# A change to a kernel

A Trainium2 kernel in raw Bass. Each change is traced through the code before it is run; then its result is given, and at the end why.

## The inputs

The reference program's inputs, by name, type and shape:

~~~text
dense_ctx: float32 [512, 16]
ids: int32 [512, 8]
tbl_0: float32 [1250, 1024]
tbl_1: float32 [1250, 1024]
tbl_2: float32 [1250, 1024]
tbl_3: float32 [1250, 1024]
tbl_4: float32 [1000, 1024]
tbl_5: float32 [12500, 1024]
tbl_6: float32 [1250, 1024]
tbl_7: float32 [1000, 1024]
W_top1: float32 [1040, 512]
b_top1: float32 [512]
W_top2: float32 [512, 256]
b_top2: float32 [256]
W_top3: float32 [256, 1]
L0_rec_Wn1: float32 [1024, 1024]
L0_rec_bn1: float32 [1024]
L0_rec_Wn2: float32 [1024, 1024]
L0_rec_bn2: float32 [1024]
L0_rec_Wa1: float32 [2048, 1024]
L0_rec_ba1: float32 [1024]
L0_rec_Wa2: float32 [1024, 1024]
L0_rec_ba2: float32 [1024]
L0_rec_Wo1: float32 [2048, 1024]
L0_rec_bo1: float32 [1024]
L0_rec_Wo2: float32 [1024, 1024]
L0_rec_bo2: float32 [1024]
L0_rec_not_idx: int32 [2]
L0_rec_and_pairs: int32 [2, 2]
L0_rec_or_pairs: int32 [1, 2]
~~~

## The kernel

This version passes the check below. Parts that the changes do not touch are left out, as marked.

~~~python
from contextlib import ExitStack
import concourse.bass as bass
from concourse import mybir
FP32 = mybir.dt.float32
FP32R = mybir.dt.float32r
INT32 = mybir.dt.int32
ALU = mybir.AluOpType
ACT = mybir.ActivationFunctionType
AX = mybir.AxisListType
P = 128
B = 512
F = 8
H = 1024
KT = H // P
Q = 4
QC = H // Q
GROUPS = B // 32
BT = B // P
D1, D2, DENSE = 512, 256, 16
DG = 32
TOP1_PIECES = D1 // P
SLOTS = 8
PAIR_SLOTS = SLOTS - 2
SLOT_BUF = [0, 1, 4, 5, 6, 7, 6, 7]
T0_BUF, T1_BUF = 0, 1
ROW_BUF, SETUP_BUF = 2, 7
V_BUF, Z_BUF, TOP_BUF, LAST_BUF = 4, 5, 6, 7
BN1, BN2, BA1, BO1, BA2, BO2, BT1, BT2, W3 = 0, 8, 16, 24, 32, 40, 48, 52, 54
COLS = 56
C_ROW4, C_ROW, C_FIELD, C_BUF = 0, 8, 16, 24
CONSTS = 32
I_TILE, I_PICK, I_GROUP = 0, BT * F, BT * F + SLOTS
INTS = I_GROUP + GROUPS * F
P1, P2, Q5, Q6, Q7, P4, Q3 = range(7)
BANK_A, BANK_B = 4, 0
IDLE_PRODUCTS = 28
def bank_of(m):
    return (m + 4) % 8
STAGE_ENTRY = [0, 7, 14]
BY_HALVES = 2
STAGE_HALVES = [1, 1, 2]
OZ, TOP = 28, 36
ENTRIES = 38
QUARTERS_OF = [4] * OZ + [8] * (TOP - OZ) + [4] * 2
FIRST = [sum(QUARTERS_OF[:e]) for e in range(ENTRIES + 1)]
QUARTERS = FIRST[ENTRIES]
PIECES = QUARTERS // 2 + 1
DENSE_K = 8 * KT + TOP1_PIECES
def half_batch(i):
    return slice(256 * i, 256 * i + 256)
def stage_of(e):
    return 0 if e < 7 else 1 if e < 14 else 2
def product_of(e):
    s = stage_of(e)
    return (e - STAGE_ENTRY[s]) // STAGE_HALVES[s]
def half_of(e):
    s = stage_of(e)
    return (e - STAGE_ENTRY[s]) % STAGE_HALVES[s]
def last_half(e):
    return half_of(e) == STAGE_HALVES[stage_of(e)] - 1
def entry_of(s, j, half=0):
    return STAGE_ENTRY[s] + j * STAGE_HALVES[s] + half
def matrix_of(e):
    if e >= OZ:
        return 4 + (e - OZ) // 2
    return stage_of(e) + half_of(e)
LOADED = {P1: (0, 0), P2: (1, 0), Q7: (0, 1), Q3: (1, 1)}
ADDED = {Q5: (0, 1), Q6: (1, 1), Q7: (1, 1), P4: (1, 0)}
R_SLOT = 4
R_PIECES = [2 * e + h for s in range(3) for j in (P2, Q7, Q3) for half in range(STAGE_HALVES[s])
            for e in [entry_of(s, j, half)] for h in range(2)]
def raw_slot(n):
    if n >= 2 * OZ:
        return (n - 2 * OZ) % 7
    if n in R_PIECES:
        return R_SLOT + R_PIECES.index(n) % 3
    s, half = stage_of(n // 2), half_of(n // 2)
    return 2 * (half if s == 2 else s) + n % 2
RAW_LOADED, W_SUMMED = {}, {}
# ... lines 80 to 83 left out
        _loads[_slot] += 16
    RAW_LOADED[_n] = _loads[_slot]
    if _j in ADDED and _n // 2 != entry_of(0, Q5):
        _sums[_slot] += 16
        W_SUMMED[_n] = _sums[_slot]
def x_done(e, kk):
    return 4 * e + 2 * kk + 2 if e < 2 else 8 + 2 * (e - 2) + kk + 1
P1_KEPT, Q6_KEPT, Q7_KEPT, STAGE_KEPT = 0, 4, 8, 12
C11_EV, C22_EV, C12_EV, STAGE_EV = 0, 4, 8, 12
S1, S3, S2, S4 = range(4)
SUMS_AT = {
    (0, S1, 0): (2, 8), (0, S3, 0): (2, 9), (0, S2, 0): (9, 9), (0, S4, 0): (12, 13),
    (1, S1, 0): (29, 30), (1, S3, 0): (31, 31), (1, S2, 0): (33, 35), (1, S4, 0): (37, 39),
    (2, S1, 0): (65, 67), (2, S1, 1): (68, 71), (2, S3, 0): (72, 74), (2, S2, 0): (75, 76),
    (2, S3, 1): (76, 77), (2, S2, 1): (79, 80), (2, S4, 0): (81, 82), (2, S4, 1): (83, 84),
}
SUMS = sorted((t, key, i) for key, at in SUMS_AT.items() for i, t in enumerate(at))
SUM_COUNT = {(*key, i): n + 1 for n, (t, key, i) in enumerate(SUMS)}
SPLIT_AT = {1: (2, 4), 2: (2, 3), TOP - 1: (3, 5), TOP: (0, 1)}
TURNS_AT = {1: (1, 1, 7, 7), 2: (15, 16, 19, 23), 3: (24, 27, 28, 32), 4: (36, 40, 44, 47),
            5: (55, 56, 59, 60), 6: (95, 99, 103, 107), 7: (111, 112, 117, 119)}
def sum_done(s, which, half, kk):
    return max(SUM_COUNT[s, which, half, i] for i in range(2)) if s == 0 else SUM_COUNT[s, which, half, kk]
def dlrm_tower(nc, table, ints, weights, cols, consts, identity, dense_t, w_dense, out, zero_row):
    table_quarters = table.rearrange("v (q c) -> (v q) c", q=Q)
    with ExitStack() as ctx:
        def sb(name, shape, dt):
            return ctx.enter_context(nc.sbuf_tensor(name, shape, dt))
        def sem(name):
            return ctx.enter_context(nc.semaphore(name))
        XR = sb("XR", [P, 8, KT, B], FP32)
        XO = sb("XO", [P, 8, 2, B], FP32R)
        WO = sb("WO", [P, 2, 2, 1024], FP32R)
        WR = sb("WR", [P, 7, 1024], FP32)
        ident = sb("ident", [P, P], FP32R)
# ... lines 119 to 123 left out
        inv = sb("inv", [P, 1], FP32)
        wti = sb("wti", [P, 2], FP32)
        final_bias = sb("final_bias", [P, KT], FP32)
        PS = ctx.enter_context(nc.psum_tensor("PS", [P, KT, B], FP32))
        XO_f = XO[:, :, :, :].rearrange("p k s b -> p k s b")
        WO_t = WO[:, :, :, :].rearrange("p r s (m k c) -> p r s m k c", m=2, k=4)
        def flat(buf):
            return XR[:, buf, :, :].rearrange("p k b -> p (k b)")
        setup_f = flat(SETUP_BUF)
        at = [0]
        def scratch(n):
            at[0] += n
            return setup_f[:, at[0] - n:at[0]]
# ... lines 137 to 154 left out
        prods = scratch((SLOTS - 1) * GROUPS * F)
        def rest_tile(b):
            k = 4 + 2 * (b % 2)
            return XR[:, V_BUF + b // 2, k:k + 2, :].rearrange("p k b -> p (k b)")
        Lf = flat(LAST_BUF)
        dense_raw = Lf[0:3 * DG, 0:B + D1]
        dense_x, dense_w = XO[0:3 * DG, 3, 0, :], XO[0:3 * DG, 3, 1, :]
        h2 = [Lf[:, 2 * B + B * k:3 * B + B * k] for k in range(D2 // P)]
        y_sb = Lf[0:1, 4 * B:5 * B]
        ints_in, consts_in, ident_in_done, cols_in, dense_in, out_done = (
            sem(n) for n in ("ints_in", "consts_in", "ident_in", "cols_in", "dense_in", "out_done"))
        chain = sem("chain")
        rows0_ready, rows1_ready, ident_ready, setup_done = (
# ... lines 168 to 173 left out
        x_hi, x_lo = sem("x_hi"), sem("x_lo")
        quarter = sem("quarter")
        field_in = {(s, h): sem(f"field_in{s}_{h}") for s in range(1, SLOTS) for h in range(2)}
        turned = sem("turned")
        t1_sum, sums = sem("t1_sum"), sem("sums")
        kept, dve_ev, pair_sums = sem("kept"), sem("dve_ev"), sem("pair_sums")
        c_out = {c: sem(f"{c}_out") for c in ("C11", "C12", "C21", "C22")}
        or_out, zr_ready, z_out = sem("or_out"), sem("zr_ready"), sem("z_out")
        rest_in = [sem(f"rest_in{b}") for b in range(BT)]
        dense_zero, dense_hi, dense_lo = sem("dense_zero"), sem("dense_hi"), sem("dense_lo")
        top1_out, top_hi, top_lo = sem("top1_out"), sem("top_hi"), sem("top_lo")
        top2_done, h2_ready, y_done, y_ready = (sem(n) for n in ("top2_done", "h2_ready", "y_done", "y_ready"))
        def turned_count(slot, h):
            return 4 * (slot - 1) + 2 * h + 2
        def staging(slot, h):
            if slot in (6, 7):
                return flat({(6, 0): 3, (6, 1): 4, (7, 0): 5, (7, 1): 4}[slot, h])[:, 0:8 * QC]
            if slot == 5:
                return flat(2 + h)[:, 0:8 * QC]
            return flat({1: 4, 2: 5, 3: 6, 4: 7}[slot])[:, 8 * QC * h:8 * QC * (h + 1)]
        def source(e, kk, regs):
# ... lines 195 to 197 left out
                if s == 2 and j in (P1, P2, P4):
                    slot = (2 if j in (P1, P2) else 4) + half
                    k0 = k + (0 if j == P1 else 4)
                    return XR[:, bass.ds(regs[slot], 1), k0:k0 + 2, :].rearrange("p o k b -> p (o k) b")
                buf, k0 = operand_place(s, j, half)
                return XR[:, buf, k0 + k:k0 + k + 2, :]
            if e < OZ + 4:
                slot, k0 = 6 + (e - OZ) // 2, 4 * (e % 2) + k
                return XR[:, bass.ds(regs[slot], 1), k0:k0 + 2, :].rearrange("p o k b -> p (o k) b")
            buf, k0 = (2 + (e - OZ - 4) // 2 if e < TOP else Z_BUF), 4 * (e % 2) + k
            return XR[:, buf, k0:k0 + 2, :]
        def operand_place(s, j, half):
            if s == 2:
                return {Q5: (2 + half, 4), Q6: (4 + half, 0), Q7: (6 + half, 0), Q3: (4 + half, 4)}[j]
            one, two, s1 = ((0, 1, (2, 4)) if s == 0 else (3, 2, (1, 4)))
            return {P1: (one, 0), P2: (one, 4), Q5: s1, Q6: (one, 0), Q7: (two, 0), P4: (two, 4), Q3: (one, 4)}[j]
        def out_place(s, which):
            one, two = ((2, 3), (1, 0), (2, 3))[s]
            return {"C11": (one, 0), "C12": (one, 4), "C21": (two, 0), "C22": (two, 4)}[which]
        def place(s, which, m):
            buf, k = out_place(s, which)
            return XR[:, buf, k + m, :]
        BIAS = [BN1, BN2, BA1]
        FUNC = [ACT.Relu, ACT.Tanh, ACT.Relu]
        def bias_of(s, which, m):
            c = BIAS[s] + (4 if which in ("C12", "C22") else 0) + m
            return col[:, c:c + 1]
        def pair_regs(eng, slots):
            return {s: eng.value_load(tab[0:1, s - 2:s - 1], min_val=0, max_val=7) for s in slots}
        def block_rows(n):
            e, h = n // 2, n % 2
            if e < OZ:
                kh, mh = LOADED[product_of(e)]
                return 8 * matrix_of(e) + 4 * mh + 2 * h, kh
            if n < 2 * OZ + 32:
                i = n - 2 * OZ
                return 8 * (4 + i // 8) + 2 * (i % 4), i // 4 % 2
            i = n - 2 * OZ - 32
            return 8 * KT + 2 * (i % 2), i // 2
        def quadrant_rows(block, kh):
            return weights[block:block + 2, :, 512 * kh:512 * (kh + 1)].rearrange("m p c -> p m c")
        def raw_piece(slot):
            return WR[:, slot, :].rearrange("p (m c) -> p m c", m=2)
        block = ctx.enter_context(nc.Block())
        @block.sync
        def _(sp):
            sp.dma_start(int_in, ints).then_inc(ints_in, 16)
            def load(n):
                slot = raw_slot(n)
                sp.dma_start(raw_piece(slot), quadrant_rows(*block_rows(n))).then_inc(raw_in[slot], 16)
            def load_after(n, split):
                sp.wait_ge(w_lo, split + 1)
                load(n)
            load(0)
            load(1)
            for b in range(BT):
                sp.wait_ge(x0_in[b], 16)
            load(2)
            load(3)
            for h in range(2):
                sp.dma_start(raw_piece(2 + h), quadrant_rows(4 + 2 * h, 0)).then_inc(raw_in[2 + h], 16)
            load(8)
            for h in range(2):
                sp.wait_ge(t1_sum, h + 1)
                load(14 + h)
            for n, split in ((9, 2), (12, 3), (13, 8), (16, 9), (28, 10), (29, 11), (17, 12), (22, 13), (23, 16),
                             (26, 17), (27, 22), (32, 23), (30, 24), (31, 25), (33, 26), (34, 27), (35, 32), (44, 33),
                             (45, 34), (46, 35), (47, 44), (52, 45), (53, 46), (54, 47), (56, 48), (57, 49), (58, 50),
                             (59, 51), (55, 52), (60, 53), (61, 54), (62, 55)):
                load_after(n, split)
            for n in range(63, PIECES - 1):
                load_after(n, n - 7)
            sp.wait_ge(x_lo, x_done(OZ + 3, 1))
            sp.wait_ge(dense_zero, 1)
            for i in range(3):
                sp.dma_start(dense_raw[DG * i:DG * i + DENSE, 0:B], dense_t).then_inc(dense_in, 16)
                sp.dma_start(dense_raw[DG * i:DG * i + DENSE, B:], w_dense).then_inc(dense_in, 16)
            last = PIECES - 1
            sp.wait_ge(w_lo, last - 6)
            sp.dma_start(WR[:, raw_slot(last), :],
                         weights[DENSE_K:DENSE_K + 1, :, :].rearrange("o p c -> p (o c)"))\
                .then_inc(raw_in[raw_slot(last)], 16)
            sp.wait_ge(y_ready, 1)
            sp.dma_start(out.rearrange("b o -> o b"), y_sb).then_inc(out_done, 16)
            sp.wait_ge(out_done, 16)
        @block.gpsimd
        def _(pool):
# ... lines 285 to 288 left out
            def gather_half(slot, h, groups=range(8)):
                to = staging(slot, h)
                for g in groups:
                    pool.indirect_dma_start(
                        to[:, QC * g:QC * (g + 1)], None, table_quarters,
                        bass.IndirectOffsetOnAxis(ap=rows[:, slot - 1, 8 * h + g:8 * h + g + 1], axis=0),
                    ).then_inc(field_in[slot, h], 16)
            def add_quadrant(n, split):
                e, h, slot = n // 2, n % 2, raw_slot(n)
                kh, mh = ADDED[product_of(e)]
                if split is None:
                    pool.wait_ge(raw_in[slot], RAW_LOADED[n])
                else:
                    pool.wait_ge(w_lo, split + 1)
                pool.dma_start(raw_piece(slot), quadrant_rows(8 * matrix_of(e) + 4 * mh + 2 * h, kh),
                               accum_op=ALU.add).then_inc(w_sum[slot], 16)
            def add_piece(s, j, h, half=0):
                e = entry_of(s, j, half)
                before = None if j == Q7 else entry_of(s, {Q5: P1, Q6: Q5, P4: Q6}[j], half)
                add_quadrant(2 * e + h, None if before is None else 2 * before + h)
# ... lines 309 to 351 left out
            for f in range(F):
                for b in range(BT):
                    if f:
                        pool.wait_ge(rest_in[b], 16 * f)
                    pool.indirect_dma_start(
                        rest_tile(b), None, table,
                        bass.IndirectOffsetOnAxis(ap=rows_rest[:, b, f:f + 1], axis=0),
                        compute_op=ALU.add if f else ALU.bypass,
                    ).then_inc(rest_in[b], 16)
        @block.scalar
        def _(act):
# ... lines 363 to 365 left out
            def split_w(n):
                slot = raw_slot(n)
                if n // 2 == entry_of(0, Q5):
                    act.wait_ge(t1_sum, n % 2 + 1)
                elif n in W_SUMMED:
                    act.wait_ge(w_sum[slot], W_SUMMED[n])
                else:
                    act.wait_ge(raw_in[slot], RAW_LOADED[n])
                if n >= 2:
                    act.wait_ge(quarter, 2 * n - 2)
                nc.scalar.activation(WO[:, n % 2, 0, :], WR[:, slot, :], ACT.Copy).then_inc(w_hi, 1)
            def split_x(e, kk):
                act.wait_ge(quarter, FIRST[e - 1])
                s1 = 4 * (e % 2) + 2 * kk
                scale = 1.0
                if e < OZ:
                    s, j, half = stage_of(e), product_of(e), half_of(e)
                    if e == BY_HALVES:
                        act.wait_ge(sums, SUM_COUNT[0, S1, 0, kk])
                    elif j in (Q5, Q6, Q7, Q3):
                        act.wait_ge(sums, sum_done(s, {Q5: S1, Q6: S2, Q7: S3, Q3: S4}[j], half, kk))
                    elif s == 0:
                        act.wait_ge(turned, turned_count(1, 1))
                    elif s == 1:
                        act.wait_ge(c_out[{P1: "C21", P2: "C22", P4: "C12"}[j]], 2 * kk + 2)
                    else:
                        for c in ("C11", "C21") if j == P1 else ("C12", "C22"):
                            act.wait_ge(c_out[c], 8)
                        act.wait_ge(turned, turned_count((4 if j == P4 else 2) + half, 1))
                    if j in (Q6, Q7):
                        scale = -1.0
                elif e < OZ + 4:
                    act.wait_ge(turned, turned_count(6 + (e - OZ) // 2, 1))
                elif e < OZ + 6:
                    act.wait_ge(pair_sums, 4 * (e % 2) + 2 * kk + 2)
                elif e < TOP:
                    act.wait_ge(or_out, 4 * (e % 2) + 2 * kk + 2)
                else:
                    act.wait_ge(z_out, 4 * (e % 2) + 2 * kk + 2)
                if e == BY_HALVES:
                    nc.scalar.activation(XO[:, 0:4, 0, half_batch(kk)], XR[:, 2, 4:8, half_batch(kk)], ACT.Copy)\
                        .then_inc(x_hi, 1)
                    return
                nc.scalar.activation(XO[:, s1:s1 + 2, 0, :], source(e, kk, regs), ACT.Copy, scale=scale)\
                    .then_inc(x_hi, 1)
            def activate(s, which, ev, m):
                act.wait_ge(dve_ev, STAGE_EV * s + ev + m + 1)
                nc.scalar.activation(place(s, which, m), place(s, which, m), FUNC[s],
                                     bias=bias_of(s, which, m)).then_inc(c_out[which], 1)
            def activate_later(t):
                e = max(i for i in range(ENTRIES) if FIRST[i] <= t)
                m = t - FIRST[e]
                if e < OZ and last_half(e) and product_of(e) in (P2, Q7):
                    activate(stage_of(e), *{P2: ("C11", C11_EV), Q7: ("C22", C22_EV)}[product_of(e)], m)
            def evacuate(t):
                e = max(i for i in range(ENTRIES) if FIRST[i] <= t)
                m = t - FIRST[e]
                if e < OZ:
# ... lines 424 to 426 left out
                    if j in (P1, Q6, Q7):
                        which, n = {P1: ("C11", P1_KEPT), Q6: ("C12", Q6_KEPT), Q7: ("C22", Q7_KEPT)}[j]
                        act.wait_ge(quarter, t + 1)
                        if e == 0:
                            act.wait_ge(x0_turned, KT)
                        elif s == 2 and j == P1:
                            act.wait_ge(turned, turned_count(5, 0))
                        nc.scalar.activation(place(s, which, m), PS[:, BANK_A + m, :], ACT.Copy).then_inc(kept, 1)
                    elif j == P4:
                        act.wait_ge(quarter, t + 1)
                        if s == 2:
                            act.wait_ge(turned, turned_count(6, 0))
                        nc.scalar.activation(place(s, "C21", m), PS[:, BANK_A + m, :], FUNC[s],
                                             bias=bias_of(s, "C21", m)).then_inc(c_out["C21"], 1)
                    elif j == Q3:
                        activate(s, "C12", C12_EV, m)
                elif e == OZ + 3:
                    act.wait_ge(quarter, t + 1)
                    if m == 0:
                        act.wait_ge(pair_sums, KT)
                    nc.scalar.activation(XR[:, 3, m, :], PS[:, bank_of(m), :], ACT.Relu,
                                         bias=col[:, BO1 + m:BO1 + m + 1])\
                        .then_inc(or_out, 1)
                elif e == TOP + 1:
                    act.wait_ge(quarter, t + 1)
                    nc.scalar.activation(XR[:, TOP_BUF, m, :], PS[:, bank_of(m), :], ACT.Relu,
                                         bias=col[:, BT1 + m:BT1 + m + 1])\
                        .then_inc(top1_out, 1)
                    act.wait_ge(top1_out, m + 1)
                    nc.scalar.activation(XO[:, m, 0, :], XR[:, TOP_BUF, m, :], ACT.Copy).then_inc(top_hi, 1)
            split_w(0)
            split_w(1)
            for half in range(2):
                for k in range(4 * half, 4 * half + 4):
                    act.wait_ge(x0_turned, k + 1)
                    nc.scalar.activation(XO[:, k, 0, :], PS[:, k % 4, :], ACT.Copy).then_inc(x_hi, 1)
                for k in range(4 * half, 4 * half + 4):
                    act.wait_ge(x_lo, k + 1)
                    nc.scalar.activation(XR[:, 0, k, :], PS[:, k % 4, :], ACT.Copy).then_inc(x0_raw, 1)
            act.wait_ge(cols_in, 16)
            regs = {}
            for e in range(ENTRIES):
                n_q = QUARTERS_OF[e]
                split_at = SPLIT_AT.get(e, (1, 2))
                for m in range(n_q):
                    t = FIRST[e] + m
                    if t == FIRST[TOP + 1]:
                        act.wait_ge(dense_in, 16 * 6)
                        act.wait_ge(quarter, t)
                        for i, to in enumerate((dense_x, dense_w)):
                            nc.scalar.activation(to, dense_raw[:, B * i:B * (i + 1)], ACT.Copy).then_inc(dense_hi, 1)
                    if t and t % 2 == 0:
                        split_w(t // 2 + 1)
# ... lines 480 to 499 left out
        def _(dve):
            links = [0]
            def link(ins):
                links[0] += 1
                ins.then_inc(chain, 1)
                dve.wait_ge(chain, links[0])
            V_ = nc.vector
# ... lines 507 to 524 left out
            def slot_rows(first, n):
                for s in range(first, first + n):
                    last = V_.tensor_tensor(prods[:, (s - 1) * GROUPS * F:s * GROUPS * F].rearrange(gf, f=F), row4_gf,
                                            hot_sf[:, s, :].unsqueeze(1).broadcast_to([P, GROUPS, F]), ALU.mult)
                link(last)
                a, b = (first - 1) * GROUPS, (first - 1 + n) * GROUPS
                link(V_.tensor_reduce(rows_f[:, a:b], prods[:, a * F:b * F].rearrange("p (n f) -> p n f", f=F),
                                      AX.X, ALU.add))
                return V_.tensor_copy(rows[:, first - 1:first - 1 + n, :].rearrange("p s g -> p (s g)"), rows_f[:, a:b])
# ... lines 534 to 540 left out
            def split_w(n):
                dve.wait_ge(w_hi, n + 1)
                V_.tensor_tensor(WO[:, n % 2, 1, :], WR[:, raw_slot(n), :], WO[:, n % 2, 0, :].bitcast(FP32),
                                 ALU.subtract).then_inc(w_lo, 1)
# ... lines 545 to 573 left out
            V_.tensor_scalar(wti[:, :], wt, inv[:, 0:1], None, ALU.mult)
            dve.wait_ge(cols_in, 16)
            link(V_.scalar_tensor_tensor(out=final_bias[:, :], in0=col[:, BA2:BA2 + KT], scalar=2.0,
                                         in1=col[:, BO2:BO2 + KT], op0=ALU.mult, op1=ALU.add))
            V_.tensor_scalar(final_bias[:, :], final_bias[:, :], inv[:, 0:1], None, ALU.mult).then_inc(setup_done, 1)
            for k in range(KT):
                dve.wait_ge(x_hi, k + 1)
                V_.tensor_tensor(XO[:, k, 1, :], PS[:, k % 4, :], XO[:, k, 0, :].bitcast(FP32), ALU.subtract)\
                    .then_inc(x_lo, 1)
            def split_x(e, kk):
                s1 = 4 * (e % 2) + 2 * kk
                dve.wait_ge(x_hi, x_done(e, kk))
                hi, lo = XO[:, s1:s1 + 2, 0, :].bitcast(FP32), XO[:, s1:s1 + 2, 1, :]
                if e == BY_HALVES:
                    V_.tensor_tensor(XO[:, 0:4, 1, half_batch(kk)], XR[:, 2, 4:8, half_batch(kk)],
                                     XO[:, 0:4, 0, half_batch(kk)].bitcast(FP32), ALU.subtract).then_inc(x_lo, 1)
                elif e < OZ and product_of(e) in (Q6, Q7):
                    V_.scalar_tensor_tensor(out=lo, in0=source(e, kk, regs), scalar=-1.0, in1=hi, op0=ALU.mult,
                                            op1=ALU.subtract).then_inc(x_lo, 1)
                else:
                    V_.tensor_tensor(lo, source(e, kk, regs), hi, ALU.subtract).then_inc(x_lo, 1)
            def turn(slot, i):
                h, b = i // 2, 128 * i
                dve.wait_ge(field_in[slot, h], 16 * 8)
                if i == 0 and slot > 1:
                    dve.wait_ge(turned, turned_count(slot - 1, 1))
                if i == 0 and slot > 5:
                    dve.wait_ge(x_lo, x_done(entry_of(2, P4, slot - 6), 1))
                V_.transpose(XR[:, SLOT_BUF[slot], :, b:b + 128].rearrange("p k (g b) -> p g k b", b=32),
                             staging(slot, h)[:, 1024 * (i % 2):1024 * (i % 2 + 1)]
                             .rearrange("p (g h k) -> p g k h", g=4, k=KT)).then_inc(turned, 1)
            def of_slot(slot, k):
                return XR[:, bass.ds(regs[slot], 1), k:k + 2, :].rearrange("p o k b -> p (o k) b")
            def operand_sum(s, which, half, i):
                def made(w, part):
                    dve.wait_ge(sums, SUM_COUNT[s, w, half, part])
                if s == 0:
                    sl = slice(256 * i, 256 * i + 256)
# ... lines 612 to 645 left out
                else:
                    out, one, two = s1, a21, a22
                V_.tensor_tensor(out, one, two, ALU.subtract).then_inc(sums, 1)
            def combine(t, products):
                e = max(i for i in range(ENTRIES) if FIRST[i] <= t)
                m = t - FIRST[e]
                if e >= OZ or not last_half(e) or product_of(e) not in products:
                    return
                s, j = stage_of(e), product_of(e)
                to, n, op = {P2: ("C11", P1_KEPT, ALU.add), Q7: ("C22", Q7_KEPT, ALU.subtract),
                             Q3: ("C12", Q6_KEPT, ALU.subtract)}[j]
                dve.wait_ge(kept, STAGE_KEPT * s + n + m + 1)
                if j != Q7:
                    dve.wait_ge(quarter, t + 1)
                V_.tensor_tensor(place(s, to, m), PS[:, BANK_B + m, :], place(s, to, m), op).then_inc(dve_ev, 1)
            def evacuate(t):
                e = max(i for i in range(ENTRIES) if FIRST[i] <= t)
                m = t - FIRST[e]
                if e < OZ:
                    return
                if e == TOP - 1:
                    dve.wait_ge(quarter, t + 1)
                    V_.scalar_tensor_tensor(out=XR[:, Z_BUF, m, :], in0=PS[:, bank_of(m), :], scalar=inv[:, 0:1],
                                            in1=XR[:, 0, m, :], op0=ALU.mult, op1=ALU.add).then_inc(z_out, 1)
                elif e == TOP + 1:
                    dve.wait_ge(top_hi, m + 1)
                    V_.tensor_tensor(XO[:, m, 1, :], XR[:, TOP_BUF, m, :], XO[:, m, 0, :].bitcast(FP32), ALU.subtract)\
                        .then_inc(top_lo, 1)
            def pair_sum(t):
                e = max(i for i in range(ENTRIES) if FIRST[i] <= t)
                m = t - FIRST[e]
                if e >= OZ or stage_of(e) != 2 or not last_half(e) or product_of(e) not in (P4, Q3):
                    return
                c, other = ("C11", "C21") if product_of(e) == P4 else ("C12", "C22")
                for which in (c, other):
                    dve.wait_ge(c_out[which], 8 + m + 1)
                V_.tensor_tensor(place(2, c, m), place(2, c, m), place(2, other, m), ALU.add).then_inc(pair_sums, 1)
            regs = {}
            for e in range(ENTRIES):
                split_at = SPLIT_AT.get(e, (1, 2))
                for m in range(QUARTERS_OF[e]):
                    t = FIRST[e] + m
                    if t == FIRST[TOP + 1]:
                        for i, to in enumerate((dense_x, dense_w)):
                            lo = slice(DG * (i + 1), DG * (i + 2))
                            dve.wait_ge(dense_hi, i + 1)
                            V_.tensor_tensor(to[lo, :], dense_raw[lo, B * i:B * (i + 1)], to[lo, :].bitcast(FP32),
                                             ALU.subtract).then_inc(dense_lo, 1)
                    if t:
                        evacuate(t - 1)
# ... lines 696 to 705 left out
                    if t == 3:
                        for h in range(2):
                            dve.wait_ge(raw_in[2 + h], 16)
                            V_.tensor_tensor(WR[:, h, :], WR[:, h, :], WR[:, 2 + h, :], ALU.add).then_inc(t1_sum, 1)
                    for slot, at in TURNS_AT.items():
                        for i in range(4):
# ... lines 712 to 714 left out
                        if at == t:
                            operand_sum(*key, i)
                    if t == FIRST[BY_HALVES]:
                        split_x(BY_HALVES, 1)
                    if t == 24:
                        regs.update(pair_regs(dve, range(2, SLOTS)))
                    if FIRST[OZ + 4] <= t < FIRST[OZ + 4] + 8:
                        k = t - FIRST[OZ + 4]
                        if k == 0:
                            dve.wait_ge(x_lo, x_done(OZ + 3, 1))
                            V_.memset(dense_raw, 0.0).then_inc(dense_zero, 1)
                        V_.tensor_scalar(XR[:, 0, k, :], XR[:, 0, k, :], wti[:, 0:1], final_bias[:, k:k + 1],
                                         ALU.mult, ALU.add).then_inc(zr_ready, 1)
                        dve.wait_ge(zr_ready, 2 * k + 1)
                        V_.scalar_tensor_tensor(out=XR[:, 0, k, :], in0=XR[:, 1, k, :], scalar=wti[:, 1:2],
                                                in1=XR[:, 0, k, :], op0=ALU.mult, op1=ALU.add).then_inc(zr_ready, 1)
            evacuate(QUARTERS - 1)
        @block.tensor
        def _(pe):
            def product(bank, slot, i, x0, first, last, before_k=None, cols=slice(0, B)):
                for k in range(4):
                    if before_k is not None:
                        before_k(k)
                    for n, (ws, xs) in enumerate(((0, 0), (0, 1), (1, 0))):
                        mm = nc.tensor.matmul(PS[:, bank, cols], WO_t[:, slot, ws, i, k, :], XO[:, x0 + k, xs, cols],
                                              start=first and k == 0 and n == 0, stop=last and k == 3 and n == 2,
                                              skip_group_check=True)
                return mm
            def dense_part(m):
                if m == 0:
                    pe.wait_ge(dense_lo, 2)
                return nc.tensor.matmul(PS[:, bank_of(m), :], dense_w[:, P * m:P * (m + 1)], dense_x,
                                        start=False, stop=True, skip_group_check=True)
            def entry(e, first, last, bank_free, and_then=None):
                for m in range(QUARTERS_OF[e]):
                    t = FIRST[e] + m
                    if t % 2 == 0:
                        pe.wait_ge(w_lo, t // 2 + 1)
                    if first:
                        bank_free(m)
                    mm = product(bank_of(m), t // 2 % 2, t % 2, 4 * (e % 2), first, last,
                                 (lambda k: k % 2 or pe.wait_ge(x_lo, x_done(e, k // 2))) if m == 0 else None)
                    if and_then is not None:
                        mm = and_then(m)
                    mm.then_inc(quarter, 1)
            pe.wait_ge(ident_ready, 1)
            def turn_x0(b, k):
                tile = flat(ROW_BUF)[:, H * b:H * (b + 1)].rearrange("p (c k) -> p k c", k=KT)
                return nc.tensor.transpose(PS[:, k % 4, P * b:P * (b + 1)], tile[:, k, :], ident[:, :].bitcast(FP32))
            def keep_running(n):
                for _ in range(n):
                    nc.tensor.matmul(PS[:, KT - 1, 0:P], ident[:, :], ident[:, :], start=True, stop=True)
            keep_running(IDLE_PRODUCTS)
            for b in range(BT):
                pe.wait_ge(x0_in[b], 16)
                for k in range(4):
                    turn = turn_x0(b, k)
                    if b == BT - 1:
                        turn.then_inc(x0_turned, 1)
                keep_running(2 if b < BT - 1 else 6)
            for e in range(OZ):
                s, j, half = stage_of(e), product_of(e), half_of(e)
                def bank_ready(m, s=s, j=j):
                    if j == P1 and s:
                        pe.wait_ge(c_out["C21"], 4 * (s - 1) + m + 1)
                    elif j == P2 and s == 0:
                        pe.wait_ge(x0_raw, 4 + m + 1)
# ... lines 782 to 808 left out
                for m in range(4):
                    t = FIRST[e] + m
                    if t % 2 == 0:
                        pe.wait_ge(w_lo, t // 2 + 1)
                    if half == 0:
                        bank_ready(m)
                    def x_there(k, e=e):
                        if e < 2:
                            pe.wait_ge(x_lo, 4 * e + k + 1)
                        elif k % 2 == 0:
                            pe.wait_ge(x_lo, x_done(e, k // 2))
                    product(bank0 + m, t // 2 % 2, t % 2, x0, fresh, last_half(e), x_there if m == 0 else None)\
                        .then_inc(quarter, 1)
                    if t == 0:
                        for k in range(4, KT):
                            pe.wait_ge(x0_raw, k - 3)
                            for b in range(BT):
                                turn = turn_x0(b, k)
                            turn.then_inc(x0_turned, 1)
            def or_free(m):
                if m < 4:
                    pe.wait_ge(c_out["C21"], 8 + m + 1)
                else:
                    pe.wait_ge(dve_ev, 2 * STAGE_EV + C12_EV + m - 4 + 1)
            def no_wait(m):
                pass
            def z_free(m):
                pe.wait_ge(or_out, m + 1)
            entry(OZ, True, False, or_free)
            for e in (OZ + 1, OZ + 2, OZ + 3):
                entry(e, False, e == OZ + 3, no_wait)
            entry(OZ + 4, True, False, z_free)
            entry(OZ + 5, False, False, no_wait)
            for b in range(BT):
                pe.wait_ge(rest_in[b], 16 * F)
            for m in range(KT):
                for b in range(BT):
                    tile = rest_tile(b).rearrange("p (c k) -> p k c", k=KT)
                    nc.tensor.matmul(PS[:, bank_of(m), P * b:P * (b + 1)], tile[:, m, :], ident[:, :].bitcast(FP32),
                                     start=False, stop=False, skip_group_check=True)
            for e in (OZ + 6, OZ + 7):
                entry(e, False, e == OZ + 7, no_wait)
            entry(TOP, True, False, lambda m: pe.wait_ge(z_out, m + 1))
            entry(TOP + 1, False, False, no_wait, dense_part)
            last = PIECES - 1
            pe.wait_ge(w_lo, last + 1)
            w2 = WO[:, last % 2, :, :].rearrange("p s (k m c) -> p s k m c", k=D1 // P, m=D2 // P)
            for k in range(D1 // P):
                pe.wait_ge(top_lo, k + 1)
                for m in range(D2 // P):
                    for n, (ws, xs) in enumerate(((0, 0), (0, 1), (1, 0))):
                        mm = nc.tensor.matmul(PS[:, m, :], w2[:, ws, k, m, :], XO[:, k, xs, :],
                                              start=k == 0 and n == 0, stop=k == D1 // P - 1 and n == 2)
                    if k == D1 // P - 1:
                        mm.then_inc(top2_done, 1)
            for k in range(D2 // P):
                pe.wait_ge(h2_ready, k + 1)
                mm = nc.tensor.matmul(PS[0:1, 2, :], col[:, W3 + k:W3 + k + 1], h2[k],
                                      start=k == 0, stop=k == D2 // P - 1)
            mm.then_inc(y_done, 1)
def kernel(**inputs):
    import numpy as np
# ... lines 871 to 875 left out
    zero_row = int(starts[-1])
    def cut(w, m_tiles=KT):
        return w.reshape(P, KT, P, m_tiles).transpose(3, 0, 1, 2).reshape(m_tiles, P, KT * P)
    wa1, wo1 = a["L0_rec_Wa1"], a["L0_rec_Wo1"]
# ... lines 880 to 894 left out
    arrays = {
        "table": np.concatenate([*tables, np.zeros((1, H), np.float32)]),
        "ints": np.concatenate([by_tile, np.broadcast_to(picks, (P, SLOTS)), np.tile(by_group, (Q, 1))], axis=1),
# ... lines 898 to 906 left out
    for name, x in arrays.items():
        arrays[name] = x = np.ascontiguousarray(x)
        args.append(nc.dram_tensor(name, x.shape, mybir.dt.from_np(x.dtype), kind="ExternalInput").ap())
    out = nc.dram_tensor("out", (B, 1), FP32, kind="ExternalOutput").ap()
# ... lines 911 to 914 left out
~~~

## The check

Each version is built for the chip and then run in the instruction-level simulator with its race detector on. The run must end, and the outputs must be finite and agree with the reference within bounds. A version can fail by a data race, a semaphore race, a deadlock, NaN or inf, wrong values, a read of memory that it has not written, or a refusal by the build. The simulator fills memory that was never written with NaN and refuses most reads of bytes that still belong to an earlier tile. The race detector takes semaphore waits and drains, with what follows from them, as order. Queue order serves between TensorE's matmuls and transposes, except in the row-tile case below; on another engine it does not order a compute instruction's write after an earlier compute instruction's read, whatever the distance. It also counts as data races, when nothing orders them, two engines on one PSUM bank and 32-partition quadrant, reads included; two matmuls from different row tiles of one tiling mode into one bank and quadrant; and two Pool instructions in which different Q7 cores both read or both write the same 16 partitions, the cores being counted from each operand's start partition. A wait on an engine's compute instruction covers its earlier compute instructions. Most reads of SBUF or PSUM bytes last written under another tensor's name are refused, padding included.

## Change 1, to the kernel above

~~~diff
--- before.py
+++ after.py
@@ -39,9 +39,13 @@
 STAGE_ENTRY = [0, 7, 14]
 BY_HALVES = 2
 STAGE_HALVES = [1, 1, 2]
-OZ, TOP = 28, 36
-ENTRIES = 38
-QUARTERS_OF = [4] * OZ + [8] * (TOP - OZ) + [4] * 2
+OZ, Z, TOP = 28, 32, 40
+ENTRIES = 42
+QUARTERS_OF = [4] * OZ + [8] * (Z - OZ) + [4] * (ENTRIES - Z)
+Z_PARTS = [(6, 0, 0), (6, 1, 0), (7, 0, 0), (7, 1, 0), (7, 1, 1), (7, 0, 1), (6, 1, 1), (6, 0, 1)]
+KEPT_X = (Z + 4, Z + 5)
+def x_slot(e):
+    return 4 * (e % 2) if e < Z + 4 else 4 * ((e + 1) % 2)
 FIRST = [sum(QUARTERS_OF[:e]) for e in range(ENTRIES + 1)]
 QUARTERS = FIRST[ENTRIES]
 PIECES = QUARTERS // 2 + 1
@@ -61,8 +65,6 @@
 def entry_of(s, j, half=0):
     return STAGE_ENTRY[s] + j * STAGE_HALVES[s] + half
 def matrix_of(e):
-    if e >= OZ:
-        return 4 + (e - OZ) // 2
     return stage_of(e) + half_of(e)
 LOADED = {P1: (0, 0), P2: (1, 0), Q7: (0, 1), Q3: (1, 1)}
 ADDED = {Q5: (0, 1), Q6: (1, 1), Q7: (1, 1), P4: (1, 0)}
@@ -87,7 +89,7 @@
         _sums[_slot] += 16
         W_SUMMED[_n] = _sums[_slot]
 def x_done(e, kk):
-    return 4 * e + 2 * kk + 2 if e < 2 else 8 + 2 * (e - 2) + kk + 1
+    return 4 * e + 2 * kk + 2 if e < 2 else 8 + 2 * (e - 2 - sum(e >= i for i in KEPT_X)) + kk + 1
 P1_KEPT, Q6_KEPT, Q7_KEPT, STAGE_KEPT = 0, 4, 8, 12
 C11_EV, C22_EV, C12_EV, STAGE_EV = 0, 4, 8, 12
 S1, S3, S2, S4 = range(4)
@@ -99,7 +101,7 @@
 }
 SUMS = sorted((t, key, i) for key, at in SUMS_AT.items() for i, t in enumerate(at))
 SUM_COUNT = {(*key, i): n + 1 for n, (t, key, i) in enumerate(SUMS)}
-SPLIT_AT = {1: (2, 4), 2: (2, 3), TOP - 1: (3, 5), TOP: (0, 1)}
+SPLIT_AT = {1: (2, 4), 2: (2, 3), TOP: (0, 1)}
 TURNS_AT = {1: (1, 1, 7, 7), 2: (15, 16, 19, 23), 3: (24, 27, 28, 32), 4: (36, 40, 44, 47),
             5: (55, 56, 59, 60), 6: (95, 99, 103, 107), 7: (111, 112, 117, 119)}
 def sum_done(s, which, half, kk):
@@ -158,7 +160,7 @@
             return XR[:, V_BUF + b // 2, k:k + 2, :].rearrange("p k b -> p (k b)")
         Lf = flat(LAST_BUF)
         dense_raw = Lf[0:3 * DG, 0:B + D1]
-        dense_x, dense_w = XO[0:3 * DG, 3, 0, :], XO[0:3 * DG, 3, 1, :]
+        dense_x, dense_w = XO[0:3 * DG, KT - 1, 0, :], XO[0:3 * DG, KT - 1, 1, :]
         h2 = [Lf[:, 2 * B + B * k:3 * B + B * k] for k in range(D2 // P)]
         y_sb = Lf[0:1, 4 * B:5 * B]
         ints_in, consts_in, ident_in_done, cols_in, dense_in, out_done = (
@@ -180,6 +182,7 @@
         c_out = {c: sem(f"{c}_out") for c in ("C11", "C12", "C21", "C22")}
         or_out, zr_ready, z_out = sem("or_out"), sem("zr_ready"), sem("z_out")
         rest_in = [sem(f"rest_in{b}") for b in range(BT)]
+        z_part, rest_turned, rest_added = sem("z_part"), sem("rest_turned"), sem("rest_added")
         dense_zero, dense_hi, dense_lo = sem("dense_zero"), sem("dense_hi"), sem("dense_lo")
         top1_out, top_hi, top_lo = sem("top1_out"), sem("top_hi"), sem("top_lo")
         top2_done, h2_ready, y_done, y_ready = (sem(n) for n in ("top2_done", "h2_ready", "y_done", "y_ready"))
@@ -201,11 +204,14 @@
                     return XR[:, bass.ds(regs[slot], 1), k0:k0 + 2, :].rearrange("p o k b -> p (o k) b")
                 buf, k0 = operand_place(s, j, half)
                 return XR[:, buf, k0 + k:k0 + k + 2, :]
-            if e < OZ + 4:
+            if e < Z:
                 slot, k0 = 6 + (e - OZ) // 2, 4 * (e % 2) + k
                 return XR[:, bass.ds(regs[slot], 1), k0:k0 + 2, :].rearrange("p o k b -> p (o k) b")
-            buf, k0 = (2 + (e - OZ - 4) // 2 if e < TOP else Z_BUF), 4 * (e % 2) + k
-            return XR[:, buf, k0:k0 + 2, :]
+            if e < TOP:
+                matrix, kh, _ = Z_PARTS[e - Z]
+                return XR[:, matrix - 4, 4 * kh + k:4 * kh + k + 2, :]
+            k0 = 4 * (e - TOP) + k
+            return XR[:, Z_BUF, k0:k0 + 2, :]
         def operand_place(s, j, half):
             if s == 2:
                 return {Q5: (2 + half, 4), Q6: (4 + half, 0), Q7: (6 + half, 0), Q3: (4 + half, 4)}[j]
@@ -229,11 +235,14 @@
             if e < OZ:
                 kh, mh = LOADED[product_of(e)]
                 return 8 * matrix_of(e) + 4 * mh + 2 * h, kh
-            if n < 2 * OZ + 32:
+            if 2 * n < FIRST[Z]:
                 i = n - 2 * OZ
                 return 8 * (4 + i // 8) + 2 * (i % 4), i // 4 % 2
-            i = n - 2 * OZ - 32
-            return 8 * KT + 2 * (i % 2), i // 2
+            i = n - FIRST[Z] // 2
+            if 2 * n < FIRST[TOP]:
+                matrix, kh, mh = Z_PARTS[i // 2]
+                return 8 * matrix + 4 * mh + 2 * (i % 2), kh
+            return 8 * KT + 2 * (i % 2), i // 2 - len(Z_PARTS)
         def quadrant_rows(block, kh):
             return weights[block:block + 2, :, 512 * kh:512 * (kh + 1)].rearrange("m p c -> p m c")
         def raw_piece(slot):
@@ -267,7 +276,7 @@
                 load_after(n, split)
             for n in range(63, PIECES - 1):
                 load_after(n, n - 7)
-            sp.wait_ge(x_lo, x_done(OZ + 3, 1))
+            sp.wait_ge(x_lo, x_done(Z - 1, 1))
             sp.wait_ge(dense_zero, 1)
             for i in range(3):
                 sp.dma_start(dense_raw[DG * i:DG * i + DENSE, 0:B], dense_t).then_inc(dense_in, 16)
@@ -375,8 +384,10 @@
                     act.wait_ge(quarter, 2 * n - 2)
                 nc.scalar.activation(WO[:, n % 2, 0, :], WR[:, slot, :], ACT.Copy).then_inc(w_hi, 1)
             def split_x(e, kk):
+                if e in KEPT_X:
+                    return
                 act.wait_ge(quarter, FIRST[e - 1])
-                s1 = 4 * (e % 2) + 2 * kk
+                s1 = x_slot(e) + 2 * kk
                 scale = 1.0
                 if e < OZ:
                     s, j, half = stage_of(e), product_of(e), half_of(e)
@@ -394,14 +405,13 @@
                         act.wait_ge(turned, turned_count((4 if j == P4 else 2) + half, 1))
                     if j in (Q6, Q7):
                         scale = -1.0
-                elif e < OZ + 4:
+                elif e < Z:
                     act.wait_ge(turned, turned_count(6 + (e - OZ) // 2, 1))
-                elif e < OZ + 6:
-                    act.wait_ge(pair_sums, 4 * (e % 2) + 2 * kk + 2)
                 elif e < TOP:
-                    act.wait_ge(or_out, 4 * (e % 2) + 2 * kk + 2)
+                    matrix, kh, _ = Z_PARTS[e - Z]
+                    act.wait_ge(pair_sums if matrix == 6 else or_out, 4 * kh + 2 * kk + 2)
                 else:
-                    act.wait_ge(z_out, 4 * (e % 2) + 2 * kk + 2)
+                    act.wait_ge(rest_added if e == TOP else z_out, 2 * kk + 2)
                 if e == BY_HALVES:
                     nc.scalar.activation(XO[:, 0:4, 0, half_batch(kk)], XR[:, 2, 4:8, half_batch(kk)], ACT.Copy)\
                         .then_inc(x_hi, 1)
@@ -440,7 +450,7 @@
                                              bias=bias_of(s, "C21", m)).then_inc(c_out["C21"], 1)
                     elif j == Q3:
                         activate(s, "C12", C12_EV, m)
-                elif e == OZ + 3:
+                elif e == Z - 1:
                     act.wait_ge(quarter, t + 1)
                     if m == 0:
                         act.wait_ge(pair_sums, KT)
@@ -453,7 +463,7 @@
                                          bias=col[:, BT1 + m:BT1 + m + 1])\
                         .then_inc(top1_out, 1)
                     act.wait_ge(top1_out, m + 1)
-                    nc.scalar.activation(XO[:, m, 0, :], XR[:, TOP_BUF, m, :], ACT.Copy).then_inc(top_hi, 1)
+                    nc.scalar.activation(XO[:, 4 + m, 0, :], XR[:, TOP_BUF, m, :], ACT.Copy).then_inc(top_hi, 1)
             split_w(0)
             split_w(1)
             for half in range(2):
@@ -581,7 +591,9 @@
                 V_.tensor_tensor(XO[:, k, 1, :], PS[:, k % 4, :], XO[:, k, 0, :].bitcast(FP32), ALU.subtract)\
                     .then_inc(x_lo, 1)
             def split_x(e, kk):
-                s1 = 4 * (e % 2) + 2 * kk
+                if e in KEPT_X:
+                    return
+                s1 = x_slot(e) + 2 * kk
                 dve.wait_ge(x_hi, x_done(e, kk))
                 hi, lo = XO[:, s1:s1 + 2, 0, :].bitcast(FP32), XO[:, s1:s1 + 2, 1, :]
                 if e == BY_HALVES:
@@ -663,14 +675,26 @@
                 m = t - FIRST[e]
                 if e < OZ:
                     return
-                if e == TOP - 1:
+                if e in (Z + 3, TOP - 1):
                     dve.wait_ge(quarter, t + 1)
-                    V_.scalar_tensor_tensor(out=XR[:, Z_BUF, m, :], in0=PS[:, bank_of(m), :], scalar=inv[:, 0:1],
-                                            in1=XR[:, 0, m, :], op0=ALU.mult, op1=ALU.add).then_inc(z_out, 1)
+                    k = m
+                    if e == TOP - 1:
+                        k = 4 + m
+                        dve.wait_ge(rest_added, k + 1)
+                    V_.scalar_tensor_tensor(out=XR[:, Z_BUF, k, :], in0=PS[:, bank_of(k), :], scalar=inv[:, 0:1],
+                                            in1=XR[:, 0, k, :], op0=ALU.mult, op1=ALU.add)\
+                        .then_inc(z_part if e == Z + 3 else z_out, 1)
                 elif e == TOP + 1:
                     dve.wait_ge(top_hi, m + 1)
-                    V_.tensor_tensor(XO[:, m, 1, :], XR[:, TOP_BUF, m, :], XO[:, m, 0, :].bitcast(FP32), ALU.subtract)\
-                        .then_inc(top_lo, 1)
+                    V_.tensor_tensor(XO[:, 4 + m, 1, :], XR[:, TOP_BUF, m, :], XO[:, 4 + m, 0, :].bitcast(FP32),
+                                     ALU.subtract).then_inc(top_lo, 1)
+            def add_rest(k):
+                dve.wait_ge(rest_turned, k + 1)
+                to = XR[:, Z_BUF, k, :] if k < 4 else XR[:, 0, k, :]
+                if k < 4:
+                    dve.wait_ge(z_part, k + 1)
+                V_.scalar_tensor_tensor(out=to, in0=PS[:, bank_of(k % 4), :], scalar=inv[:, 0:1], in1=to,
+                                        op0=ALU.mult, op1=ALU.add).then_inc(rest_added, 1)
             def pair_sum(t):
                 e = max(i for i in range(ENTRIES) if FIRST[i] <= t)
                 m = t - FIRST[e]
@@ -718,10 +742,12 @@
                         split_x(BY_HALVES, 1)
                     if t == 24:
                         regs.update(pair_regs(dve, range(2, SLOTS)))
-                    if FIRST[OZ + 4] <= t < FIRST[OZ + 4] + 8:
-                        k = t - FIRST[OZ + 4]
+                    if e in (TOP - 2, TOP - 1):
+                        add_rest(4 * (e - TOP + 2) + m)
+                    if FIRST[Z] <= t < FIRST[Z] + 8:
+                        k = t - FIRST[Z]
                         if k == 0:
-                            dve.wait_ge(x_lo, x_done(OZ + 3, 1))
+                            dve.wait_ge(x_lo, x_done(Z - 1, 1))
                             V_.memset(dense_raw, 0.0).then_inc(dense_zero, 1)
                         V_.tensor_scalar(XR[:, 0, k, :], XR[:, 0, k, :], wti[:, 0:1], final_bias[:, k:k + 1],
                                          ALU.mult, ALU.add).then_inc(zr_ready, 1)
@@ -745,14 +771,14 @@
                     pe.wait_ge(dense_lo, 2)
                 return nc.tensor.matmul(PS[:, bank_of(m), :], dense_w[:, P * m:P * (m + 1)], dense_x,
                                         start=False, stop=True, skip_group_check=True)
-            def entry(e, first, last, bank_free, and_then=None):
+            def entry(e, first, last, bank_free, and_then=None, mh=0):
                 for m in range(QUARTERS_OF[e]):
                     t = FIRST[e] + m
                     if t % 2 == 0:
                         pe.wait_ge(w_lo, t // 2 + 1)
                     if first:
                         bank_free(m)
-                    mm = product(bank_of(m), t // 2 % 2, t % 2, 4 * (e % 2), first, last,
+                    mm = product(bank_of(4 * mh + m), t // 2 % 2, t % 2, x_slot(e), first, last,
                                  (lambda k: k % 2 or pe.wait_ge(x_lo, x_done(e, k // 2))) if m == 0 else None)
                     if and_then is not None:
                         mm = and_then(m)
@@ -832,23 +858,30 @@
                     pe.wait_ge(dve_ev, 2 * STAGE_EV + C12_EV + m - 4 + 1)
             def no_wait(m):
                 pass
-            def z_free(m):
-                pe.wait_ge(or_out, m + 1)
             entry(OZ, True, False, or_free)
-            for e in (OZ + 1, OZ + 2, OZ + 3):
-                entry(e, False, e == OZ + 3, no_wait)
-            entry(OZ + 4, True, False, z_free)
-            entry(OZ + 5, False, False, no_wait)
-            for b in range(BT):
-                pe.wait_ge(rest_in[b], 16 * F)
-            for m in range(KT):
+            for e in range(OZ + 1, Z):
+                entry(e, False, e == Z - 1, no_wait)
+            def turn_rest(k):
                 for b in range(BT):
                     tile = rest_tile(b).rearrange("p (c k) -> p k c", k=KT)
-                    nc.tensor.matmul(PS[:, bank_of(m), P * b:P * (b + 1)], tile[:, m, :], ident[:, :].bitcast(FP32),
-                                     start=False, stop=False, skip_group_check=True)
-            for e in (OZ + 6, OZ + 7):
-                entry(e, False, e == OZ + 7, no_wait)
-            entry(TOP, True, False, lambda m: pe.wait_ge(z_out, m + 1))
+                    turn = nc.tensor.transpose(PS[:, bank_of(k % 4), P * b:P * (b + 1)], tile[:, k, :],
+                                               ident[:, :].bitcast(FP32))
+                turn.then_inc(rest_turned, 1)
+            for e in range(Z, TOP):
+                mh = Z_PARTS[e - Z][2]
+                if e == TOP - 2:
+                    for b in range(BT):
+                        pe.wait_ge(rest_in[b], 16 * F)
+                    for k in range(4):
+                        pe.wait_ge(z_part, k + 1)
+                        turn_rest(k)
+                elif e == TOP - 1:
+                    for k in range(4, KT):
+                        pe.wait_ge(rest_added, k - 3)
+                        turn_rest(k)
+                entry(e, e in (Z, Z + 4), e in (Z + 3, TOP - 1), lambda m, mh=mh: pe.wait_ge(or_out, 4 * mh + m + 1),
+                      None, mh)
+            entry(TOP, True, False, lambda m: pe.wait_ge(rest_added, 4 + m + 1))
             entry(TOP + 1, False, False, no_wait, dense_part)
             last = PIECES - 1
             pe.wait_ge(w_lo, last + 1)
@@ -857,7 +890,7 @@
                 pe.wait_ge(top_lo, k + 1)
                 for m in range(D2 // P):
                     for n, (ws, xs) in enumerate(((0, 0), (0, 1), (1, 0))):
-                        mm = nc.tensor.matmul(PS[:, m, :], w2[:, ws, k, m, :], XO[:, k, xs, :],
+                        mm = nc.tensor.matmul(PS[:, m, :], w2[:, ws, k, m, :], XO[:, 4 + k, xs, :],
                                               start=k == 0 and n == 0, stop=k == D1 // P - 1 and n == 2)
                     if k == D1 // P - 1:
                         mm.then_inc(top2_done, 1)
~~~

### Trace

1. Hunks in order.
 - Constants: `Z`=32, `TOP`=40, `ENTRIES`=42; `Z_PARTS`, `KEPT_X`=(36,37), `x_slot`.
 - `matrix_of`, `x_done` and `SPLIT_AT` are edited.
 - `dense_x`/`dense_w` move to XO index 7.
 - New semaphores: `z_part`, `rest_turned`, `rest_added`.
 - `source` and `block_rows` follow `Z_PARTS`.
 - The SP wait is renamed.
 - ACT: `split_x` skips kept entries and has new waits; the or evacuation is at `Z - 1`; the top result goes to XO 4..7.
 - DVE: same skip; z is evacuated in two halves; `add_rest` is new.
 - PE: `entry` gains `mh`; `turn_rest` transposes into banks 4..7, replacing the accumulating identity matmuls; `z_free` is gone; top2 reads XO 4..7.

2. Counts. FIRST[28]=112, FIRST[32]=144, FIRST[36]=160, FIRST[38]=168, FIRST[39]=172, FIRST[40]=176, FIRST[42]=184. Formerly 112+64+8=184 too, so PIECES stays 93 and the load list and `raw_slot` keep their numbers.

3. Weights in `block_rows`. For n=56..71, 2n<144 holds and the old formula stays. n=72 gives part (6,0,0), rows 48,49, kh 0. n=80 gives i=8, part (7,1,1), rows 56+4=60, kh 1. n=87 gives part (6,0,1), rows 48+4+2=54, kh 0. n=88 gives row 64, kh 8-8=0; n=91 gives row 66, kh 1. The eight parts cover both matrices, both kh and both mh once. Entry 36 starts at t=160, piece 80: it matches.

4. X slots. `x_slot`: entries 32..35 give 0,4,0,4; 36 and 37 give 4,0; 38,39 give 4,0; 40,41 give 4,0. Entry 36 needs matrix 7, kh 1, left by 35 in slot 4; entry 37 needs kh 0, left by 34 in slot 0. Does anything overwrite them? The next split is of 38 into slot 4, behind `act.wait_ge(quarter, FIRST[e - 1])` = 164, the end of 36. Entry 39 waits 168, the end of 37; 40 waits 172, the end of 38; 41 waits 176, the end of 39. Every reuse is ordered.

5. `x_done`. Entry 35: 8+66+1=75 and 76. Entry 36: 8+2*(34-1)+1=75, 76. Entry 37: 8+2*(35-2)+1=75, beyond entry 34's 73 and 74. Entry 38: 8+2*34+1=77, the next increment after 76 since 36 and 37 make none. Entry 41: 83, 84. ACT and DVE both return for `KEPT_X`, so `x_hi` and `x_lo` stay level.

6. Sources. Entry 38 reads XR[2, 4..7], entry 39 XR[2, 0..3], entries 34 and 35 XR[3]. Pair sums are made at `place(2, c, m)`, buffer 2; the or output is `XR[:, 3, m, :]`. Waits: entry 35 on `or_out` 6 and 8; entry 34 on 2 and 4. ACT issues its own or_out increments by t=144 and splits 34 at t=149 or so. They are right.

7. Banks in the z phase. Entries 32..35 have mh 0, banks 4..7; 36..39 have mh 1, `bank_of(4+m)` = 0..3. At 32 m=0, PE waits or_out 1, which released bank 4; at 36 m=0 it waits or_out 5, which released bank 0. `first` holds at 32 and 36, `last` at 35 and 39. Each group begins by overwriting its bank, so stale written-bits do not matter.

8. First z half. At t=157..160 DVE waits quarter 157..160, reads bank 4+m and XR[0,m], writes XR[5,m], m=0..3. Is XR[0,m] ordered after the zr writes on the same engine? Those end at t=151; DVE splits entry 35 at t=153 and 154, PE waits for x_lo 75 and 76, and the quarter wait follows, so completion is transitive. The Trainium skill warns that the DVE pipeline flush is no such fence; here a semaphore path exists.

9. Does writing XR[5,0..3] harm a rest tile? `rest_tile` uses k=4..7 of buffers 4 and 5: disjoint. The slot operands read through `regs` finish with entry 31's split, before quarter 157. Later, z writes k=4..7 in buffer 5 over rest tiles 2 and 3. PE's turns 4..7 precede entry 39, and DVE waits quarter 173 or more plus `rest_added` 5 or more. All tile reads are complete by then.

10. Turns. Before entry 38, PE waits `rest_in` 128 for each b, then `z_part` k+1, and transposes into bank 4+k: the DVE read of that bank is done. Four transposes fill columns 0..511; even if each start clears the bank's bits, data stays. The operands have `turn_x0`'s form. DVE `add_rest(k)` waits `rest_turned` k+1, then for k<4 `z_part` k+1, and adds inv*rest in place. Turns 4..7 wait `rest_added` 1..4, so bank 4+k%4 has been read. TOP's m waits `rest_added` 4+m+1: bank 4+m is free again. No engine pair shares a bank unordered.

11. Values. For k<4, Z = inv*z + zr, then + inv*rest. For k>=4, XR[0,k] becomes zr + inv*rest, then Z = inv*z + that. Formerly rest was accumulated in PSUM before scaling: the same sum. The transpose equals `tile.T @ ident`. `rest_added` k+1 precedes the reread of XR[0,k].

12. Can the new waits form a cycle? DVE at t=168 waits `rest_turned` 1; PE needs entry 37 finished (piece 83, split at t=164), z_part 1 (t=157) and rest_in. Piece 84 is split at t=166, piece 85 at t=168; that split needs only quarter 168 and could stand either side of `add_rest(0)`, since turn 0 comes before entry 38. At t=172 DVE waits rest_turned 5: PE has entry 38's weights and x (splits at 165,166) and rest_added 1. Split of 40 at t=173,174 waits rest_added 2 and 4, done by t=171. Split of 41 at t=176,177 waits z_out 2 and 4; z_out 4 comes from `evacuate(175)` at t=176, after rest_added 8 at t=175. No cycle, assuming the split calls sit in the omitted loop lines as `split_at` implies; those lines are left out. The pool lines before the rest gathers are also left out; x_done through 35 is unchanged, so their counts are not moved.

13. Tail. Entry 40 uses XO 4..7, entry 41 XO 0..3. ACT writes dense into XO 7 after `quarter` 180, the end of entry 40. Top results go to XO 4+m after quarter 181+m; m=3 overlays dense only after the last dense matmul at quarter 184. The lo part waits top_hi. top2 reads XO 4+k after top_lo and writes banks 0 and 1, whose z reads precede later DVE increments that PE has waited on. Bank 2 likewise.

14. Legality. `add_rest` has one PSUM input plus SBUF, written to SBUF. Three more semaphores are few against the 256 on the core, of which some are reserved, though the total is partly unseen. The lambda default `mh=mh` and the positional `None, mh` match the signature of `entry`.

15. Weighing. No fault was found. The riskiest access is the reuse of banks 4..7 by turns 4..7 between two DVE reads; `pe.wait_ge(rest_added, k - 3)` closes it, with `rest_added, 4 + m + 1` closing TOP's reuse. What remains open is the omitted loop lines. The forecast is a pass.

Verdict before the run: it passes the check (chance of passing: 90 in 100).

### Result

The version passed the check. It also gave the right result on a Trainium2 chip.

## Why change 1 passed

A near version deadlocked:

~~~text
DeadlockException: Deadlock detected!
simulate(): machine quiescent with 47 timeline(s) still parked — deadlock:
  core 0 I-1637: parked on SemWait { wait: SyncWait { sync_type: semaphore, id: 135, ant_name: Some("quarter"), wait_mode: sem_ge_imm, wait_value: Some(162), wait_reg: None }, receive_overhead_ns: 8 }
  core 0 I-185: parked on SemWait { wait: SyncWait { sync_type: semaphore, id: 132, ant_name: Some("w_lo"), wait_mode: sem_ge_imm, wait_value: Some(83), wait_reg: None }, receive_overhead_ns: 0 }
[cut]
~~~

From that version to this one:

~~~diff
--- before.py
+++ after.py
@@ -90,5 +90,5 @@
         W_SUMMED[_n] = _sums[_slot]
 def x_done(e, kk):
-    return 4 * e + 2 * kk + 2 if e < 2 else 8 + 2 * (e - 2 - (len(KEPT_X) if e > KEPT_X[1] else 0)) + kk + 1
+    return 4 * e + 2 * kk + 2 if e < 2 else 8 + 2 * (e - 2 - sum(e >= i for i in KEPT_X)) + kk + 1
 P1_KEPT, Q6_KEPT, Q7_KEPT, STAGE_KEPT = 0, 4, 8, 12
 C11_EV, C22_EV, C12_EV, STAGE_EV = 0, 4, 8, 12
~~~

Entries 36 and 37, listed in `KEPT_X`, make no split: both `split_x` functions return, and PE reuses the operands that entries 35 and 34 left. No `x_lo` increment belongs to them, so `x_done` must name an earlier count. `8 + 2 * (e - 2 - sum(e >= i for i in KEPT_X)) + kk + 1` gives 75 and 76 for both, which entry 35 reaches, and 77 and 78 for entry 38.

The near version subtracted only when `e > KEPT_X[1]`. Entry 36 then waited for 77 and 78, and entry 37 for 79 and 80. Counts 77 and 78 come from entry 38's splits, but ACT makes those only after `act.wait_ge(quarter, FIRST[e - 1])`, 164, the end of entry 36. PE therefore stopped in entry 36 with `quarter` short of 162.

The message fits. I-1637, parked on `quarter` 162, is likely ACT in `split_w(82)`, whose wait is 2*82-2. I-185, parked on `w_lo` 83, is likely SP in `load_after(89, 82)`. The message names neither engine, and the PE line is cut.

The deciding rule comes from the code: a wait may ask only for increments that can happen before it. Operand lifetime holds too: entry 38 refills slot 4 after quarter 164, and entry 39 refills slot 0 after 168.

The trace in hindsight. The forecast was right. Step 5 decided it: it recounted `x_done` as 75 and 76 for entries 36 and 37 and 77 for entry 38, and noted that both engines skip kept entries. That is where the near version broke. Step 4 closes the matching overwrite risk, and step 10 the reuse of banks 4 to 7. Step 12 assumed that the split calls sit in the left-out loop lines as `split_at` implies, and it set aside the unprinted pool lines. The pass settles both doubts for the simulator, and the correct chip result agrees. The trace named its riskiest access as the bank reuse, not the count that the near version got wrong.

To carry over. When some loop entries stop producing because they reuse an operand, recompute the cumulative wait count for each skipped entry and for the first one after it. Check that no skipped entry waits for an increment that only a later entry makes.
